# Resident last residual tile, early x prefetch into the K/V rings, and rebalanced statistics and merge schedules in a multi-core attention-plus-FFN kernel

A Trainium2 kernel in raw Bass for eight cores, reviewed for correctness before it was run.

## The reference

~~~python
import numpy as np
import jax
import jax.numpy as jnp
def _softmax(x, axis=-1):
    return jax.nn.softmax(x, axis=axis)
def _gelu(x):
    return jax.nn.gelu(x, approximate=True)
def _silu(x):
    return jax.nn.silu(x)
def _sigmoid(x):
    return jax.nn.sigmoid(x)
def _layernorm(x, axis=-1, eps=1e-5):
    m = jnp.mean(x, axis=axis, keepdims=True)
    v = jnp.var(x, axis=axis, keepdims=True)
    return (x - m) / jnp.sqrt(v + eps)
def _scatter_add(tgt, idx, src, axis=0):
    return tgt.at[idx].add(src)
def _segment_sum(src, seg, n):
    return jax.ops.segment_sum(src, seg, n)
kernel_name = 'mk_sandwich_d1_jaxref_1024_84814b'
def setup_inputs(seed: int = 0):
    np.random.seed(seed)
    _w = jnp.asarray
    def _L0_attn_setup():
        import jax, jax.numpy as jnp
        import numpy as np
        HIDDEN = 1024
        HEADS = 16
        HEAD_DIM = HIDDEN // HEADS
        SCALE = HEAD_DIM ** (-0.5)
        EPS = 1e-06
        key = jax.random.key(seed)
        k1, k2, k3, k4, k5 = jax.random.split(key, 5)
        B, S = (2, 2048)
        std = HIDDEN ** (-0.5)
        return {'x': jax.random.normal(k1, (B, S, HIDDEN), dtype=jnp.float32), 'Wq': jax.random.normal(k2, (HIDDEN, HIDDEN), dtype=jnp.float32) * std, 'Wk': jax.random.normal(k3, (HIDDEN, HIDDEN), dtype=jnp.float32) * std, 'Wv': jax.random.normal(k4, (HIDDEN, HIDDEN), dtype=jnp.float32) * std, 'Wo': jax.random.normal(k5, (HIDDEN, HIDDEN), dtype=jnp.float32) * std}
    _L0_attn_in = _L0_attn_setup()
    def _L0_ffn_setup():
        import jax, jax.numpy as jnp
        import numpy as np
        D_IN, D_HID = (1024, 4096)
        def _ternary(key, shape):
            return jax.random.randint(key, shape, -1, 2).astype(jnp.float32)
        def _tlin(x, w, s):
            return jnp.einsum('bsi,oi->bso', x, w) * s
        key = jax.random.key(seed)
        ks = jax.random.split(key, 12)
        inv = lambda fan: 1.0 / np.sqrt(fan).astype(np.float32)
        return {'x': jax.random.normal(ks[0], (4, 2048, D_IN), dtype=jnp.float32), 'w1_w': _ternary(ks[1], (D_HID, D_IN)), 'w1_s': jax.random.uniform(ks[2], (D_HID,), dtype=jnp.float32) * inv(D_IN), 'w2_w': _ternary(ks[3], (D_HID, D_IN)), 'w2_s': jax.random.uniform(ks[4], (D_HID,), dtype=jnp.float32) * inv(D_IN), 'h1_w': _ternary(ks[5], (D_HID, D_HID)), 'h1_s': jax.random.uniform(ks[6], (D_HID,), dtype=jnp.float32) * inv(D_HID), 'h2_w': _ternary(ks[7], (D_HID, D_HID)), 'h2_s': jax.random.uniform(ks[8], (D_HID,), dtype=jnp.float32) * inv(D_HID), 'w3_w': _ternary(ks[9], (D_IN, D_HID)), 'w3_s': jax.random.uniform(ks[10], (D_IN,), dtype=jnp.float32) * inv(D_HID)}
    _L0_ffn_in = _L0_ffn_setup()
    _d = {
        "L0_attn_x": _L0_attn_in["x"],
        "L0_attn_Wq": _L0_attn_in["Wq"],
        "L0_attn_Wk": _L0_attn_in["Wk"],
        "L0_attn_Wv": _L0_attn_in["Wv"],
        "L0_attn_Wo": _L0_attn_in["Wo"],
        "L0_ffn_w1_w": _L0_ffn_in["w1_w"],
        "L0_ffn_w1_s": _L0_ffn_in["w1_s"],
        "L0_ffn_w2_w": _L0_ffn_in["w2_w"],
        "L0_ffn_w2_s": _L0_ffn_in["w2_s"],
        "L0_ffn_h1_w": _L0_ffn_in["h1_w"],
        "L0_ffn_h1_s": _L0_ffn_in["h1_s"],
        "L0_ffn_h2_w": _L0_ffn_in["h2_w"],
        "L0_ffn_h2_s": _L0_ffn_in["h2_s"],
        "L0_ffn_w3_w": _L0_ffn_in["w3_w"],
        "L0_ffn_w3_s": _L0_ffn_in["w3_s"],
    }
    _x0 = _d["L0_attn_x"]
    _d["L0_attn_x"] = jax.random.normal(jax.random.fold_in(jax.random.key(seed), 1), (2, 8192, 1024), dtype=_x0.dtype)
    del _x0
    return _d
def reference(L0_attn_x, L0_attn_Wq, L0_attn_Wk, L0_attn_Wv, L0_attn_Wo, L0_ffn_w1_w, L0_ffn_w1_s, L0_ffn_w2_w, L0_ffn_w2_s, L0_ffn_h1_w, L0_ffn_h1_s, L0_ffn_h2_w, L0_ffn_h2_s, L0_ffn_w3_w, L0_ffn_w3_s):
    def _L0_attn_ref(x, Wq, Wk, Wv, Wo):
        import jax, jax.numpy as jnp
        import numpy as np
        HIDDEN = 1024
        HEADS = 16
        HEAD_DIM = HIDDEN // HEADS
        SCALE = HEAD_DIM ** (-0.5)
        EPS = 1e-06
        B, S, H = x.shape
        def proj(W):
            y = jnp.einsum('bsh,oh->bso', x, W)
            return y.reshape(B, S, HEADS, HEAD_DIM).transpose(0, 2, 1, 3)
        q, k, v = (proj(Wq), proj(Wk), proj(Wv))
        scores = jnp.einsum('bhqd,bhkd->bhqk', q, k) * SCALE
        w = jax.nn.sigmoid(scores)
        w = w / (w.sum(axis=-1, keepdims=True) + EPS)
        out = jnp.einsum('bhqk,bhkd->bhqd', w, v)
        out = out.transpose(0, 2, 1, 3).reshape(B, S, H)
        return jnp.einsum('bsh,oh->bso', out, Wo)
    def _L0_ffn_ref(x, w1_w, w1_s, w2_w, w2_s, h1_w, h1_s, h2_w, h2_s, w3_w, w3_s):
        import jax, jax.numpy as jnp
        import numpy as np
        D_IN, D_HID = (1024, 4096)
        def _ternary(key, shape):
            return jax.random.randint(key, shape, -1, 2).astype(jnp.float32)
        def _tlin(x, w, s):
            return jnp.einsum('bsi,oi->bso', x, w) * s
        h = jax.nn.silu(_tlin(x, w1_w, w1_s)) * _tlin(x, w2_w, w2_s)
        h = jax.nn.gelu(_tlin(h, h1_w, h1_s), approximate=False)
        h = jax.nn.gelu(_tlin(h, h2_w, h2_s), approximate=False)
        return _tlin(h, w3_w, w3_s)
    x = L0_attn_x
    x = x + _layernorm(_L0_attn_ref(_layernorm(x, axis=-1), L0_attn_Wq, L0_attn_Wk, L0_attn_Wv, L0_attn_Wo), axis=-1)
    x = x + _layernorm(_L0_ffn_ref(_layernorm(x, axis=-1), L0_ffn_w1_w, L0_ffn_w1_s, L0_ffn_w2_w, L0_ffn_w2_s, L0_ffn_h1_w, L0_ffn_h1_s, L0_ffn_h2_w, L0_ffn_h2_s, L0_ffn_w3_w, L0_ffn_w3_s), axis=-1)
    return x
~~~

## The kernel before

This version passed the check below.

Parts that the change does not touch are left out, as marked.

~~~python
import numpy as np
from contextlib import ExitStack
import concourse.bass as bass
import concourse.mybir as mybir
from concourse.bass_utils import run_bass_kernel_spmd
F32 = mybir.dt.float32
BF16 = mybir.dt.bfloat16
AF = mybir.ActivationFunctionType
ALU = mybir.AluOpType
D, NH, DH, NCD, DHID, NCH = 1024, 16, 64, 8, 4096, 32
S_ALL, T_OWN = 8192, 2048
QT = 512
NQT = T_OWN // QT
BLK = 512
NBLK = S_ALL // BLK
NKC = S_ALL // 128
CK = 1024
NCK = S_ALL // CK
EPS_LN = 1e-5
EPS_ATT = 1e-6
ATT_SCALE = DH ** -0.5
INV_SQRT2 = 0.7071067811865476
WO0, W12_0, H1_0, H2_0, W3_0, NWB = 0, 2, 18, 50, 82, 90
ENGS = ("pe", "act", "dve", "sy", "gp")
class Item:
    def __init__(self, cost, fn, blk=None, last=False):
        self.w, self.fn, self.blk, self.last = cost, fn, blk, last
class Builder:
# ... lines 29 to 34 left out
    def sem(self, name):
        self.sems[name] = self.ctx.enter_context(self.nc.semaphore(name))
        self.cnt[name] = 0
        return name
    def emit(self, eng, fn, waits=(), inc=None, n=1):
# ... lines 40 to 54 left out
        return (inc, self.cnt[inc])
    def dma(self, eng, dst, src, sem, waits=()):
        return self.emit(eng, lambda e: e.dma_start(dst, src), waits, inc=sem, n=16)
    def act(self, out, in_, func, waits, **more):
        return self.emit("act", lambda e: e.activation(out, in_, func, **more), waits)
    def now(self, *engs):
        return [(s, self.cnt[s]) for s in engs if self.cnt[s] > 0]
    def put_off(self, ticks, fn):
        self.steps.append((self.ticks + ticks, fn))
    def tick(self):
# ... lines 65 to 73 left out
    def tensors(self):
        nc = self.nc
        def din(n, s):
            return nc.dram_tensor(n, s, F32, kind="ExternalInput").ap()
        self.xT = din("xT", [NBLK, 128, NCD * BLK])
        self.xr = din("xr", [NKC, 128, D])
        self.wqkv = {n: din(n, [128, NCD * D]) for n in ("wq", "wk", "wv")}
        self.wb = din("wb", [NWB, 128, 4096])
        self.s1, self.s2 = din("s1", [128, NCH]), din("s2", [128, NCH])
        self.hs1, self.hs2 = din("hs1", [128, NCH]), din("hs2", [128, NCH])
        self.s3 = din("s3", [128, NCD])
        self.ident = din("ident", [128, 128])
        self.out = nc.dram_tensor("out", [NQT, NCD, 128, QT], F32, kind="ExternalOutput").ap()
        self.K_sc = nc.dram_tensor("K_sc", [NCD, 128, S_ALL], BF16).ap()
        self.V_sc = nc.dram_tensor("V_sc", [NCD, 128, S_ALL], BF16).ap()
        self.Q_sc = nc.dram_tensor("Q_sc", [NQT, NCD, 128, QT], BF16).ap()
        self.y1_sc = nc.dram_tensor("y1_sc", [NQT, NCD, 128, QT], F32).ap()
        self.slab = self.ctx.enter_context(nc.sbuf_tensor("slab", [128, 207 * 1024], mybir.dt.uint8))
        self.base = nc.sbuf_base - 207 * 1024
        P = self.place
# ... lines 94 to 107 left out
        def sm(name, cols, dtype=F32):
            nonlocal small
            t = P(name, cols, dtype, small)
            small += -(-cols * (4 if dtype == F32 else 2) // 32) * 32 / 1024
            return t
        self.onesb = sm("onesb", 128, BF16)
        self.onesf = sm("onesf", 128)
        self.idt = sm("idt", 128)
        self.rk, self.rv = sm("rk", NKC), sm("rv", NKC)
        self.s1b, self.s2b = sm("s1b", NCH), sm("s2b", NCH)
        self.hs1b, self.hs2b = sm("hs1b", NCH), sm("hs2b", NCH)
        self.he1, self.he2 = sm("he1", NCH), sm("he2", NCH)
        self.hh1, self.hh2 = sm("hh1", NCH), sm("hh2", NCH)
        self.s3b = sm("s3b", 8)
        self.epsl = sm("epsl", 8)
# ... lines 123 to 139 left out
        self.Rb = P("Rb", QT, F32, b + 161)
        self.stgB = P("stgB", NCD * D, F32, b + 88)
        self.stgA = P("stgA", NCD * D, F32, b + 120)
        self.io = [P(f"io{i}", QT, F32, b + 2 * i) for i in range(4)]
        self.y1b = P("y1b", NCD * QT, BF16, b + 8)
        self.ln2 = P("ln2", NCD * QT, BF16, b + 8)
        self.wring = [P(f"wring{i}", 4096, BF16, b + 16 + 8 * i) for i in range(3)]
        self.tmp = [P(f"tmp{i}", QT, F32, b + 40 + 2 * i) for i in range(4)]
        self.asq = P("asq", NCD * 2 * QT, BF16, b + 48)
        self.y1 = P("y1", NCD * QT, F32, b + 48)
        self.kring = [P(f"kring{i}", CK, BF16, b + 64 + 2 * i) for i in range(4)]
        self.fb1 = P("fb1", NCH * QT, BF16, b + 72)
        self.fb2 = P("fb2", NCH * QT, BF16, b + 104)
        self.f = P("f", NCD * QT, BF16, b + 104)
        self.fsq = P("fsq", NCD * QT, BF16, b + 112)
        self.tmp += [P(f"tmp{i}", QT, F32, b + 136 + 2 * (i - 4)) for i in (4, 5)]
        self.y1sq = [P(f"y1sq{i}", QT, BF16, b + (140 + i if i < 4 else 156 + i)) for i in range(NCD)]
        self.vring = [P(f"vring{i}", CK, BF16, b + 144 + 2 * i) for i in range(4)]
        self.lnm = [P(f"lnm{i}", QT, F32, b + 152 + 2 * i) for i in range(2)]
        self.lnr = [P(f"lnr{i}", QT, F32, b + 156 + 2 * i) for i in range(2)]
        self.rsx = P("rsx", QT, F32, b + 154)
        self.qst8 = [P(f"qst8_{i}", QT, BF16, 12 + i) for i in range(8)]
        ps = lambda n, c: self.ctx.enter_context(nc.psum_tensor(n, [128, c], F32))
        self.psS = ps("psS", 2048)
        self.psO = ps("psO", 512)
        self.psF = [ps(f"psF{i}", 512) for i in range(3)]
    def semaphores(self):
        names = ["pe", "act", "dve", "gp", "ld_c", "ld_wf0", "ld_wf1", "ld_wf2", "ld_wf3", "ld_wv0", "ld_wv1", "ld_wv2",
                 "ld_wv3", "ld_wq0", "ld_wq1", "ld_wq2", "ld_wq3",
                 "ld_x0", "ld_x1", "ld_r0", "ld_r1", "ld_w0", "ld_w1", "ld_w2",
                 "ld_k0", "ld_k1", "ld_k2", "ld_k3", "ld_v0", "ld_v1", "ld_v2", "ld_v3", "ld_q0", "ld_q1",
                 "ld_i0", "ld_i1", "ld_i2", "ld_i3", "st_k0", "st_k1", "st_v0", "st_v1", "st_q0", "st_q1", "st_q2", "st_q3", "st_q4", "st_q5", "st_q6", "st_q7", "st_y",
                 "st_o0", "st_o1", "st_o2", "st_o3"]
        for s in names:
            self.sem(s)
    def bank(self):
        i = self.fq.pop(0)
        return i, self.f_free[i]
    def give(self, i, waits):
        self.f_free[i] = list(waits)
        self.fq.append(i)
    def tslot(self):
        i = self.tn % 6
        self.tn += 1
        return i, self.t_free[i]
    def start(self):
        E = self.emit
# ... lines 187 to 193 left out
        quarter = [slice(i * 2 * D, (i + 1) * 2 * D) for i in range(4)]
        toks["wk"] = [self.dma("sy", self.stgA[:, sl], self.wqkv["wk"][:, sl], f"ld_wf{i}")
                      for i, sl in enumerate(quarter)]
        self.rfree = [[], []]
        self.xr_tok = {}
        toks["wv"] = [self.dma("sy", self.stgB[:, sl], self.wqkv["wv"][:, sl], f"ld_wv{i}")
                      for i, sl in enumerate(quarter)]
        for t in range(2):
            self.load_r(t)
        for src, dst in ((self.s1, self.s1b), (self.s2, self.s2b), (self.hs1, self.hs1b),
                         (self.hs2, self.hs2b), (self.ident, self.idt)):
            self.dma("sy", dst[:], src, "ld_c")
        self.c_ok = [self.dma("sy", self.s3b[:], self.s3, "ld_c")]
        self.w_ok["wk"] = self.fold(self.stgA, self.wbf["wk"], toks["wk"], 0)
        toks["wq"] = [self.dma("sy", self.stgA[:, sl], self.wqkv["wq"][:, sl], f"ld_wq{i}", self.w_ok["wk"])
                      for i, sl in enumerate(quarter)]
        self.load_x(1, toks["wv"][-1:])
        items = self.proj_items(0)
        for it in items[:4]:
            it.fn()
        self.w_ok["wv"] = self.fold(self.stgB, self.wbf["wv"], toks["wv"], 1)
        for i, it in enumerate(items[4:8]):
            self.stats_tile(i)
            it.fn()
        self.stats_rows(0, 4)
        self.vfree = [list(self.w_ok["wv"]), list(self.w_ok["wv"])]
        for i, it in enumerate(items[8:16]):
            it.fn()
            if i % 2:
                self.stats_tile(4 + i // 2)
            if i == 3:
                self.w_ok["wq"] = self.fold(self.stgA, self.wbf["wq"], toks["wq"], 0)
        for i, it in enumerate(items[16:]):
            it.fn()
            if i % 2 and i < 8:
                self.stats_tile(8 + i // 2)
        self.stats_rows(4, 12)
# ... lines 231 to 251 left out
    def load_x(self, b, waits=()):
        p = b % 2
        src = self.xT[b if b < NBLK else b - NBLK + 2]
        self.xtok[b] = self.dma("gp", self.xTb[p][:], src, f"ld_x{p}", self.xfree[p] + list(waits))
    def load_r(self, t):
        p = t % 2
        self.xr_tok[t] = self.dma("sy", self.xrb[p][:], self.xr[t], f"ld_r{p}", self.rfree[p])
    def stats_tile(self, t):
        p = t % 2
        E = self.emit
# ... lines 262 to 276 left out
    def proj_items(self, pos):
        E = self.emit
        p = pos % 2
        b = pos if pos < NBLK else pos - NBLK + 2
        items = []
        x = self.xTb[p]
        def k_item(oc):
# ... lines 284 to 293 left out
            if oc == NCD - 1:
                self.k_ok[b] = [d]
                dst = bass.AP(self.K_sc.tensor, b * BLK, [[S_ALL, 128], [128 * S_ALL, NCD], [1, BLK]])
                src = bass.AP(self.kblk[p], 0, [[NCD * BLK, 128], [BLK, NCD], [1, BLK]])
                self.k_st[b] = self.dma("sy", dst, src, f"st_k{p}", [d])
        def v_item(tk, oh):
            bk, fw = self.bank()
# ... lines 301 to 372 left out
    def att_batch(self, kt, koff, k_w, vt, voff, v_w, q_ap, q_w, kcg, first, last, add, done, evac=None,
                  rs=None):
        E = self.emit
# ... lines 376 to 428 left out
    def adds(self, dst, fresh):
        def add(wt, sig):
            E = self.emit
# ... lines 432 to 437 left out
    def normalise(self, hp, sums, s_w, o_src, o_w, more=None):
        E = self.emit
# ... lines 440 to 474 left out
    def att0_block(self, b):
        E = self.emit
        p = b % 2
        end = b == NBLK - 1
        for hp in range(NCD):
# ... lines 480 to 499 left out
            def finish(t, hp, dst, on_pe, o, plus):
# ... lines 501 to 512 left out
                if on_pe:
                    r = E("dve", lambda e: e.scalar_tensor_tensor(self.rec[:], self.psF[bk][:], EPS_ATT, dst,
                                                                  ALU.add, ALU.add), [t] + self.rec_free)
                else:
                    r = E("dve", lambda e: e.tensor_scalar_add(self.rec[:], self.psF[bk][:], EPS_ATT),
                          [t2] + self.rec_free)
# ... lines 519 to 524 left out
            for g in range(2):
                if end and g == 0 and not on_pe:
                    a = self.act(self.rhi[:], dst, AF.Copy, self.rs_tok[hp] + self.rh_free)
                    d = E("dve", lambda e, dst=dst: e.tensor_tensor(self.rlo[:], dst, self.rhi[:], ALU.subtract),
                          [a] + self.rh_free)
                    self.hl_ok = [a, d]
                kc = b * 4 + g * 2
                add = None if on_pe or end else self.adds(dst, b == 0 and g == 0)
                t = self.att_batch(self.kblk[p], hp * BLK + g * 256, self.k_ok[b], self.vblk[p], hp * BLK + g * 256,
                                   self.v_ok[b], self.q0[:, hp * QT:(hp + 1) * QT], self.q0_ok, kc,
                                   g == 0, g == 1, add, done, evac if g == 1 else None,
                                   (g == 0, g == 1 and on_pe) if end else None)
                self.kfree[p] = [t, self.k_st[b]]
                yield
    def chunk_order(self):
        for q in range(1, NQT):
            for hp in range(NCD):
                for ck in range(NCK):
                    yield q, hp, ck
    def load_kv(self, kind):
# ... lines 545 to 549 left out
        s = n % 4
        ring, src, free = ((self.kring, self.K_sc, self.kr_free) if kind == "k" else
                           (self.vring, self.V_sc, self.vr_free))
        st = self.k_st if kind == "k" else self.v_st
        b1 = (ck + 1) * CK // BLK - 1
        w = free[s] + [st[b1], st[b1 - 1]]
        self.kv_tok[kind, n] = self.dma("sy", ring[s][:], src[hp, :, ck * CK:(ck + 1) * CK], f"ld_{kind}{s}", w)
    def load_q(self, n):
        if n >= (NQT - 1) * NCD:
            return
        q, hp = 1 + n // NCD, n % NCD
        self.q_tok[n] = self.dma("sy", self.qring[n % 2][:], self.Q_sc[q, hp], f"ld_q{n % 2}",
                                 self.qr_free[n % 2] + sum(self.qst_free, []))
    def att_rest(self, n_pe):
        n = 0
        for c, (q, hp, ck) in enumerate(self.chunks):
# ... lines 566 to 568 left out
            for g in range(4):
# ... lines 570 to 572 left out
                def done(t, d, c=c, s=s, g=g, last=last, hp=hp, acc=acc, qn=qn, close=(n == n_pe)):
# ... lines 574 to 577 left out
                    if g == 3:
                        self.vr_free[s] = [t]
                        self.load_kv("v")
                    if last:
                        a = self.act(self.otmp[:], self.psO[:], AF.Copy, [t] + self.otmp_free)
                        self.o_free = [a]
                        if qn == 0:
                            self.normalise(hp, acc[:], [d] + self.rsx_ok, self.otmp[:], [a], self.rsx[:])
                        else:
                            self.normalise(hp, acc[:], [d], self.otmp[:], [a])
                t = self.att_batch(self.kring[s], g * 256, [self.kv_tok["k", c]], self.vring[s], g * 256,
                                   [self.kv_tok["v", c]], self.qring[qn % 2][:], [self.q_tok[qn]], kc,
                                   first, last, None if on_pe else self.adds(acc[:], first or n == n_pe + 1), done,
                                   None, (first, n == n_pe))
                if g == 3:
                    self.kr_free[s] = [t]
                    self.load_kv("k")
                if last:
# ... lines 596 to 598 left out
    def load_w(self):
        if not self.w_order or not self.w_slots:
            return
        blk = self.w_order.pop(0)
        s = self.w_slots.pop(0)
        t = self.dma("gp", self.wring[s][:], self.wb[blk[1]], f"ld_w{s}", self.wr_free[s])
        self.w_at[blk] = (s, t)
    def w_use(self, blk):
# ... lines 607 to 613 left out
    def ln_items(self, a_of, sq_of, ready, k, lag, load):
        E = self.emit
        def sums():
# ... lines 617 to 625 left out
            t1 = E("pe", mm(sq_of, b1), ready() + w1)
            self.ln_pe = [t1]
            m, r = self.lnm[k], self.lnr[k]
            self.ln_ok[k] = None
# ... lines 630 to 637 left out
                st["d"] = d
            def rstd():
                a = self.act(r[:], r[:], AF.Ln, [st["d"]], bias=self.epsl[:, 0:1])
                a = self.act(r[:], r[:], AF.Exp, [a], scale=-0.5)
                self.ln_ok[k] = [a, st["d"]]
            if lag:
                self.put_off(lag, small)
            else:
                small()
            self.put_off(lag + 1, rstd)
            load()
        def all_steps():
            while self.ln_ok[k] is None:
                self.tick()
        self.ln_ready[k] = all_steps
        return [Item(16, sums)]
    def chain_items(self, q):
        E = self.emit
        items = []
        A = lambda c: self.asq[:, c * 1024: c * 1024 + 512]
        SQ = lambda c: self.asq[:, c * 1024 + 512: c * 1024 + 1024]
        def wo_item(oc):
            assert self.n_norm == NCD * (q + 1), (q, self.n_norm)
            blk = (q, WO0 + oc // 4)
            wt, ww = self.w_use(blk)
            bk, fw = self.bank()
            def mm(e):
                for ic in range(NCD):
                    i = e.matmul(self.psF[bk][:], wt[:, (oc % 4) * 1024 + ic * 128:(oc % 4) * 1024 + ic * 128 + 128],
                                 self.obuf[:, ic * QT:(ic + 1) * QT], start=(ic == 0), stop=(ic == NCD - 1))
                return i
            t = E("pe", mm, ww + self.ob_ok + fw)
            if oc % 4 == 3:
                self.w_done(blk)
            def out():
                a = self.act(A(oc), self.psF[bk][:], AF.Copy, [t] + self.asq_free)
                a = self.act(SQ(oc), self.psF[bk][:], AF.Square, [t])
                self.give(bk, [a])
                self.a_ok = [a]
            self.put_off(1, out)
            if oc == NCD - 1:
                self.ob_free = [t]
        for oc in range(NCD):
            items.append(Item(8, lambda oc=oc: wo_item(oc), (q, WO0 + oc // 4), oc % 4 == 3))
        xt_of = {}
        def load(c):
            if c < NCD:
                i = c % 4
                xt_of[c] = self.dma("sy", self.io[i][:], self.xT[q, :, c * QT:(c + 1) * QT], f"ld_i{i}",
                                    self.io_free[i])
        items += self.ln_items(A, SQ, lambda: self.a_ok, 0, 1, lambda: [load(c) for c in range(4)])
        def y_item(c):
            i = c % 4
            if c == 0:
                self.ln_ready[0]()
            xt = xt_of[c]
            ts, tw = self.tslot()
            tt = self.tmp[ts]
            y = self.y1[:, c * QT:(c + 1) * QT]
            d = E("dve", lambda e: e.tensor_sub(tt[:], A(c), self.lnm[0][:]), self.ln_ok[0] + tw)
            d = E("dve", lambda e: e.tensor_mul(tt[:], tt[:], self.lnr[0][:]), [d])
            d = E("dve", lambda e: e.tensor_add(y, tt[:], self.io[i][:]), [d, xt] + self.ln_pe)
            self.t_free[ts] = [d]
            self.io_free[i] = [d]
            self.mr_free[0] = [d]
            load(c + 4)
            self.y_st = self.dma("sy", self.y1_sc[q, c], y, "st_y", [d])
            def copies():
                a = self.act(self.y1b[:, c * QT:(c + 1) * QT], y, AF.Copy, [d] + self.w12_pe)
                a = self.act(self.y1sq[c][:], y, AF.Square, [d])
                self.y_ok[c] = [a]
            if c == 0:
                self.y_ok = {}
            self.put_off(1, copies)
        for c in range(NCD):
            items.append(Item(3, lambda c=c: y_item(c)))
        def all_y():
            while len(self.y_ok) < NCD:
                self.tick()
            return self.y_ok[NCD - 1]
        items += self.ln_items(lambda c: self.y1b[:, c * QT:(c + 1) * QT],
                               lambda c: self.y1sq[c][:], all_y, 0, 1, lambda: None)
        def l_item(c):
            if c == 0:
                self.ln_ready[0]()
            ts, tw = self.tslot()
            tt = self.tmp[ts]
            d = E("dve", lambda e: e.tensor_sub(tt[:], self.y1[:, c * QT:(c + 1) * QT], self.lnm[0][:]),
                  self.ln_ok[0] + tw)
            d = E("dve", lambda e: e.tensor_mul(self.ln2[:, c * QT:(c + 1) * QT], tt[:], self.lnr[0][:]),
                  [d] + self.ln_pe)
            self.t_free[ts] = [d]
            self.mr_free[0] = [d]
            self.l_ok = [d]
            self.asq_free = [d, self.y_st]
            self.y_all[q] = [self.y_st]
        for c in range(NCD):
            items.append(Item(2, lambda c=c: l_item(c)))
        return items
    def w12_items(self, q):
        E = self.emit
        def item(oc):
            blk = (q, W12_0 + oc // 2)
            wt, ww = self.w_use(blk)
            off = (oc % 2) * 2048
# ... lines 743 to 748 left out
                                     wt[:, off + k * 1024 + ic * 128: off + k * 1024 + ic * 128 + 128],
                                     self.ln2[:, ic * QT:(ic + 1) * QT], start=(ic == 0), stop=(ic == NCD - 1))
                    return i
                toks.append(E("pe", mm, ww + self.l_ok + bks[k][1]))
            if oc % 2 == 1:
                self.w_done(blk)
            s, sw = self.tslot()
            u, uw = self.tslot()
            ba, bb = bks[0][0], bks[1][0]
            a = self.act(self.tmp[s][:], self.psF[ba][:], AF.Sigmoid, [toks[0]] + sw, scale=self.s1b[:, oc:oc + 1])
            d = E("dve", lambda e: e.scalar_tensor_tensor(self.tmp[u][:], self.psF[ba][:], self.s1b[:, oc:oc + 1],
                                                          self.tmp[s][:], ALU.mult, ALU.mult), [a] + uw)
            self.t_free[s] = [d]
            self.give(ba, [d])
            d = E("dve", lambda e: e.scalar_tensor_tensor(
                self.fb1[:, oc * QT:(oc + 1) * QT], self.psF[bb][:], self.s2b[:, oc:oc + 1], self.tmp[u][:],
                ALU.mult, ALU.mult), [toks[1], d] + self.fb1_free)
            self.t_free[u] = [d]
            self.give(bb, [d])
            self.fb1_tok[oc] = [d]
            self.w12_pe = [toks[1]]
        return [Item(10, lambda oc=oc: item(oc), (q, W12_0 + oc // 2), oc % 2 == 1) for oc in range(NCH)]
    def h_items(self, q, which):
        E = self.emit
        base, src, dst, he, hh = ((H1_0, self.fb1, self.fb2, self.he1, self.hh1) if which == 1 else
                                  (H2_0, self.fb2, self.fb1, self.he2, self.hh2))
        items = []
        st = {}
        def item(oc, part):
            blk = (q, base + oc)
            wt, ww = self.w_use(blk)
            if part == 0:
                st["bk"], st["fw"] = self.bank()
            bk = st["bk"]
            rdy = (self.fb1_tok if which == 1 else self.fb2_tok)[part * 8 + 7]
            def mm(e):
                for ic in range(part * 8, part * 8 + 8):
                    i = e.matmul(self.psF[bk][:], wt[:, ic * 128:(ic + 1) * 128], src[:, ic * QT:(ic + 1) * QT],
                                 start=(ic == 0), stop=(ic == NCH - 1))
                return i
            t = E("pe", mm, ww + rdy + (st["fw"] if part == 0 else []))
            if part < 3:
                return
# ... lines 792 to 804 left out
            def scaled():
                u = hold["u"]
                w = self.fin_w if which == 1 else []
                a = self.act(dst[:, oc * QT:(oc + 1) * QT], self.tmp[u][:], AF.Copy, [hold["d"]] + w,
                             scale=hh[:, oc:oc + 1])
                self.t_free[u] = [a]
                (self.fb2_tok if which == 1 else self.fb1_tok)[oc] = [a]
            for k, fn in enumerate((erf, product, scaled)):
                self.put_off(k + 1, fn)
        for oc in range(NCH):
            for part in range(4):
                items.append(Item(8, lambda oc=oc, part=part: item(oc, part), (q, base + oc), part == 3))
        return items
    def w3_items(self, q):
        E = self.emit
        items = []
        st = {}
        def item(oc, part):
            blk = (q, W3_0 + oc)
            wt, ww = self.w_use(blk)
# ... lines 825 to 828 left out
            def mm(e):
                for ic in range(part * 8, part * 8 + 8):
                    i = e.matmul(self.psF[bk][:], wt[:, ic * 128:(ic + 1) * 128], self.fb1[:, ic * QT:(ic + 1) * QT],
                                 start=(ic == 0), stop=(ic == NCH - 1))
                return i
            t = E("pe", mm, ww + rdy + (st["fw"] if part == 0 else []))
            if part < 3:
                return
            self.w_done(blk)
            self.fb1_free = [t]
            self.f_ok = None
            def out():
                a = self.act(self.f[:, oc * QT:(oc + 1) * QT], self.psF[bk][:], AF.Copy, [t],
                             scale=self.s3b[:, oc:oc + 1])
                a = self.act(self.fsq[:, oc * QT:(oc + 1) * QT], self.psF[bk][:], AF.Square, [t],
                             scale=self.s3b[:, oc:oc + 1])
                self.give(bk, [a])
                self.f_ok = [a]
            self.put_off(1, out)
        for oc in range(NCD):
            for part in range(4):
                items.append(Item(8, lambda oc=oc, part=part: item(oc, part), (q, W3_0 + oc), part == 3))
        return items
    def final_items(self, q):
        E = self.emit
        F = lambda c: self.f[:, c * QT:(c + 1) * QT]
        yt_of = {}
        def load(c):
            if c < NCD:
                yt_of[c] = self.dma("sy", self.io[c % 4][:], self.y1_sc[q, c], f"ld_i{c % 4}",
                                    self.io_free[c % 4] + self.y_all[q])
        items = self.ln_items(F, lambda c: self.fsq[:, c * QT:(c + 1) * QT], lambda: self.f_ok, 1, 0,
                              lambda: [load(c) for c in range(4)])
        def item(c):
            i = c % 4
            if c == 0:
                self.ln_ready[1]()
            if c >= 2:
                load(c + 2)
            ts, tw = self.tslot()
            tt = self.tmp[ts]
            d = E("dve", lambda e: e.tensor_sub(tt[:], F(c), self.lnm[1][:]), self.ln_ok[1] + tw)
            d = E("dve", lambda e: e.tensor_mul(tt[:], tt[:], self.lnr[1][:]), [d])
            d = E("dve", lambda e: e.tensor_add(self.io[i][:], tt[:], self.io[i][:]), [d, yt_of[c]])
            self.t_free[ts] = [d]
            self.mr_free[1] = [d]
            self.io_free[i] = [self.dma("sy", self.out[q, c], self.io[i][:], f"st_o{i}", [d])]
            self.fin_w = [d] + self.ln_pe
        for c in range(NCD):
            items.append(Item(3, lambda c=c: item(c)))
        return items
    def merge(self, items, att, n):
        total = sum(i.w for i in items)
        done = made = 0
        for it in items:
            it.fn()
            done += it.w
            while made < n * done // total:
                next(att)
                made += 1
            self.tick()
    def build(self):
        self.tensors()
        self.semaphores()
        self.xtok, self.k_ok, self.v_ok, self.k_st, self.v_st = {}, {}, {}, {}, {}
        self.r_ok = {}
        self.pend, self.steps, self.ticks = None, [], 0
        self.ln_ready = [None, None]
        self.wn = self.tn = self.idn = self.n_norm = 0
        self.s_free, self.w_free, self.o_free = [[], []], [[], [], []], []
        self.t_free = [[] for _ in range(6)]
        self.rh_free = self.rec_free = self.otmp_free = self.ob_free = []
        self.acc_w = []
        self.kfree, self.vfree = [[], []], [[], []]
        self.rb_free, self.qst_free = [], [[] for _ in range(8)]
        self.rs_tok = {}
        self.dg_free = [[], []]
        self.w_ok = {}
        self.start()
        self.acc_w = self.w_ok["wv"] + self.w_ok["wq"]
        spans = {1: (2, 12, 28), 3: (4, 28, 44), 7: (4, 44, 64)}
        todo = []
        for b in range(1, NBLK):
            items = self.proj_items(b)
            if b in spans:
                n, t0, t1 = spans[b]
                todo = [list(range(t0, t1))[i::n] for i in range(n)]
                todo = [list(x) for x in np.array_split(np.arange(t0, t1), n)]
                rows = (t0, t1)
            if todo:
                part = todo.pop(0)
                st = [Item(1, lambda t=int(t): self.stats_tile(t)) for t in part]
                if not todo:
                    st.append(Item(1, lambda r=rows: self.stats_rows(*r)))
                out = []
                for i, it in enumerate(items):
                    out.append(it)
                    lo, hi = i * len(st) // len(items), (i + 1) * len(st) // len(items)
                    out += st[lo:hi]
                items = out
            self.merge(items, self.att0_block(b - 1), 16)
            if b == 12:
                self.chunks = list(self.chunk_order())
                self.kvn, self.kv_tok, self.q_tok = {"k": 0, "v": 0}, {}, {}
                self.kr_free = [self.rfree[0] + self.rfree[1] for _ in range(4)]
                self.vr_free = [list(self.w_ok["wq"]) for _ in range(4)]
                self.qr_free = [[], []]
                for _ in range(4):
                    self.load_kv("k")
                    self.load_kv("v")
                self.load_q(0)
                self.load_q(1)
        pd = self.now("pe")
        self.wr_free = [list(pd) for _ in range(3)]
        self.w_slots, self.w_at = [0, 1, 2], {}
        chain = [self.chain_items(q) for q in range(NQT)]
        last = [self.final_items(q) for q in range(NQT)]
        spans = []
        cur = []
        for q in range(NQT):
            cur += self.mix(self.w12_items(q), last[q - 1] if q else [], 2) + self.h_items(q, 1)
            h2, w3 = self.h_items(q, 2), self.w3_items(q)
            if q == NQT - 1:
                cur += h2 + w3 + last[q]
                break
            wo, ln_a, ys, ln_b, ls = self.parts(chain[q + 1])
            cur += h2[:92]
            spans.append(cur)
            cur = h2[92:100] + wo[:4] + h2[100:104] + wo[4:] + h2[104:112] + ln_a
            cur += self.mix(h2[112:], ys, 2) + w3[:3] + ln_b + self.mix(w3[3:22], ls, 2) + w3[22:]
        spans.append(cur)
        order = []
        for it in chain[0] + sum(spans, []):
            if it.blk is not None and it.blk not in order:
                order.append(it.blk)
        self.w_order = order
        for _ in range(3):
            self.load_w()
        self.merge(self.proj_items(NBLK) + self.proj_items(NBLK + 1), self.att0_block(NBLK - 1), 16)
        n_pe = 22
        att = self.att_rest(n_pe)
        for _ in range(2):
            next(att)
        p0 = self.now("pe", "act", "dve") + [self.k_st[NBLK - 1], self.k_st[NBLK - 2],
                                             self.v_st[NBLK - 1], self.v_st[NBLK - 2]] + sum(self.qst_free, [])
        self.asq_free = list(p0)
        self.t_free = [list(p0) for _ in range(6)]
        self.io_free = [list(p0) for _ in range(4)]
        self.mr_free = [list(p0), list(p0)]
        self.fb1_free, self.fin_w, self.w12_pe = list(p0), list(p0), list(p0)
# ... lines 979 to 984 left out
        per = NKC // 2 * NCD
        for i, part in enumerate(spans):
            self.merge(part, att, per - n_pe if i == 0 else per if i < 3 else 0)
            if i < 3:
                self.put_off(1, self.att_close)
        assert not self.steps
        self.fin = [(s, self.cnt[s]) for s in self.cnt if self.cnt[s] > 0]
    def parts(self, chain):
        return chain[:8], chain[8:9], chain[9:17], chain[17:18], chain[18:]
    def mix(self, main, side, lead):
        out = list(main[:lead])
        n, k = len(main) - lead, 0
        for i, it in enumerate(main[lead:]):
            out.append(it)
            while k < len(side) * (i + 1) // n:
                out.append(side[k])
                k += 1
        return out
    def realize(self):
        fin = [(self.sems[s], v) for s, v in self.fin]
        with self.nc.Block() as blk:
# ... lines 1006 to 1017 left out
            @blk.sync
            def _(sy):
                for fn in self.streams["sy"]:
                    fn(sy)
                for h, v in fin:
                    sy.wait_ge(h, v)
            @blk.gpsimd
            def _(g):
# ... lines 1026 to 1033 left out
def lay_weights(inputs):
# ... lines 1035 to 1039 left out
    wo = blocks(f32("L0_attn_Wo"), NCD, NCD)
    w1 = blocks(f32("L0_ffn_w1_w"), NCD, NCH)
    w2 = blocks(f32("L0_ffn_w2_w"), NCD, NCH)
    wb = np.empty((NWB, 128, 4096), np.float32)
    for g in range(2):
        wb[WO0 + g] = wo[4 * g:4 * g + 4].transpose(1, 0, 2).reshape(128, 4096)
    for g in range(16):
        wb[W12_0 + g] = np.stack([w1[2 * g], w2[2 * g], w1[2 * g + 1], w2[2 * g + 1]], 1).reshape(128, 4096)
    wb[H1_0:H1_0 + 32] = blocks(f32("L0_ffn_h1_w"), NCH, NCH)
    wb[H2_0:H2_0 + 32] = blocks(f32("L0_ffn_h2_w"), NCH, NCH)
    wb[W3_0:W3_0 + 8] = blocks(f32("L0_ffn_w3_w"), NCH, NCD)
    col = lambda n, k: np.ascontiguousarray(f32(n).reshape(k, 128).T)
    return {
        "wq": proj(f32("L0_attn_Wq")), "wk": proj(f32("L0_attn_Wk")), "wv": proj(f32("L0_attn_Wv")), "wb": wb,
        "s1": col("L0_ffn_w1_s", NCH), "s2": col("L0_ffn_w2_s", NCH),
        "hs1": col("L0_ffn_h1_s", NCH), "hs2": col("L0_ffn_h2_s", NCH), "s3": col("L0_ffn_w3_s", NCD),
        "ident": np.eye(128, dtype=np.float32),
    }
def lay_inputs(inputs):
# ... lines 1059 to 1061 left out
    for c in range(8):
        b, q = c // 4, c % 4
        xc = np.roll(x[b], -q * T_OWN, axis=0)
        m = {"xT": np.ascontiguousarray(xc.reshape(NBLK, BLK, NCD, 128).transpose(0, 3, 2, 1)).reshape(
                 NBLK, 128, NCD * BLK),
             "xr": np.ascontiguousarray(xc).reshape(NKC, 128, D)}
# ... lines 1068 to 1081 left out
~~~

## The change

For the last query tile the attention residual `y1` stays in SBUF until the final layer norm, so it skips the round trip through `y1_sc`. Its x chunks are loaded early into the K and V ring slots, which attention no longer needs. The row statistics are spread evenly over blocks 1 to 13, two blocks per span except the last, each two-block span finishing just before the projection that uses it. Item weights and one deferral are retuned so that attention batches fall where the PE would otherwise wait.

~~~diff
--- before.py
+++ after.py
@@ -157,8 +157,9 @@
         self.vring = [P(f"vring{i}", CK, BF16, b + 144 + 2 * i) for i in range(4)]
         self.lnm = [P(f"lnm{i}", QT, F32, b + 152 + 2 * i) for i in range(2)]
         self.lnr = [P(f"lnr{i}", QT, F32, b + 156 + 2 * i) for i in range(2)]
         self.rsx = P("rsx", QT, F32, b + 154)
+        self.xs = [P(f"xs{i}", QT, F32, b + (64 if i < 4 else 136) + 2 * i) for i in range(NCD)]
         self.qst8 = [P(f"qst8_{i}", QT, BF16, 12 + i) for i in range(8)]
         ps = lambda n, c: self.ctx.enter_context(nc.psum_tensor(n, [128, c], F32))
         self.psS = ps("psS", 2048)
         self.psO = ps("psO", 512)
@@ -655,8 +656,20 @@
         E = self.emit
         items = []
         A = lambda c: self.asq[:, c * 1024: c * 1024 + 512]
         SQ = lambda c: self.asq[:, c * 1024 + 512: c * 1024 + 1024]
+        xt_of = {}
+        end = q == NQT - 1
+        xs = (lambda c: self.xs[c]) if end else (lambda c: self.io[c % 4])
+        def load_all():
+            for c in range(NCD):
+                xt_of[c] = self.dma("sy", self.xs[c][:], self.xT[q, :, c * QT:(c + 1) * QT],
+                                    f"ld_{'kv'[c // 4]}{c % 4}", self.kr_free[c % 4] + self.vr_free[c % 4])
+        def load(c):
+            if c < NCD and not end:
+                i = c % 4
+                xt_of[c] = self.dma("sy", self.io[i][:], self.xT[q, :, c * QT:(c + 1) * QT], f"ld_i{i}",
+                                    self.io_free[i])
         def wo_item(oc):
             assert self.n_norm == NCD * (q + 1), (q, self.n_norm)
             blk = (q, WO0 + oc // 4)
             wt, ww = self.w_use(blk)
@@ -666,8 +679,10 @@
                     i = e.matmul(self.psF[bk][:], wt[:, (oc % 4) * 1024 + ic * 128:(oc % 4) * 1024 + ic * 128 + 128],
                                  self.obuf[:, ic * QT:(ic + 1) * QT], start=(ic == 0), stop=(ic == NCD - 1))
                 return i
             t = E("pe", mm, ww + self.ob_ok + fw)
+            if oc == 0 and end:
+                load_all()
             if oc % 4 == 3:
                 self.w_done(blk)
             def out():
                 a = self.act(A(oc), self.psF[bk][:], AF.Copy, [t] + self.asq_free)
@@ -678,14 +693,8 @@
             if oc == NCD - 1:
                 self.ob_free = [t]
         for oc in range(NCD):
             items.append(Item(8, lambda oc=oc: wo_item(oc), (q, WO0 + oc // 4), oc % 4 == 3))
-        xt_of = {}
-        def load(c):
-            if c < NCD:
-                i = c % 4
-                xt_of[c] = self.dma("sy", self.io[i][:], self.xT[q, :, c * QT:(c + 1) * QT], f"ld_i{i}",
-                                    self.io_free[i])
         items += self.ln_items(A, SQ, lambda: self.a_ok, 0, 1, lambda: [load(c) for c in range(4)])
         def y_item(c):
             i = c % 4
             if c == 0:
@@ -695,21 +704,21 @@
             tt = self.tmp[ts]
             y = self.y1[:, c * QT:(c + 1) * QT]
             d = E("dve", lambda e: e.tensor_sub(tt[:], A(c), self.lnm[0][:]), self.ln_ok[0] + tw)
             d = E("dve", lambda e: e.tensor_mul(tt[:], tt[:], self.lnr[0][:]), [d])
-            d = E("dve", lambda e: e.tensor_add(y, tt[:], self.io[i][:]), [d, xt] + self.ln_pe)
+            d = E("dve", lambda e: e.tensor_add(y, tt[:], xs(c)[:]), [d, xt] + self.ln_pe)
             self.t_free[ts] = [d]
             self.io_free[i] = [d]
             self.mr_free[0] = [d]
             load(c + 4)
-            self.y_st = self.dma("sy", self.y1_sc[q, c], y, "st_y", [d])
+            self.y_st = d if end else self.dma("sy", self.y1_sc[q, c], y, "st_y", [d])
             def copies():
                 a = self.act(self.y1b[:, c * QT:(c + 1) * QT], y, AF.Copy, [d] + self.w12_pe)
                 a = self.act(self.y1sq[c][:], y, AF.Square, [d])
                 self.y_ok[c] = [a]
             if c == 0:
                 self.y_ok = {}
-            self.put_off(1, copies)
+            self.put_off(2, copies)
         for c in range(NCD):
             items.append(Item(3, lambda c=c: y_item(c)))
         def all_y():
             while len(self.y_ok) < NCD:
@@ -766,9 +775,9 @@
             self.t_free[u] = [d]
             self.give(bb, [d])
             self.fb1_tok[oc] = [d]
             self.w12_pe = [toks[1]]
-        return [Item(10, lambda oc=oc: item(oc), (q, W12_0 + oc // 2), oc % 2 == 1) for oc in range(NCH)]
+        return [Item(6, lambda oc=oc: item(oc), (q, W12_0 + oc // 2), oc % 2 == 1) for oc in range(NCH)]
     def h_items(self, q, which):
         E = self.emit
         base, src, dst, he, hh = ((H1_0, self.fb1, self.fb2, self.he1, self.hh1) if which == 1 else
                                   (H2_0, self.fb2, self.fb1, self.he2, self.hh2))
@@ -852,10 +861,11 @@
     def final_items(self, q):
         E = self.emit
         F = lambda c: self.f[:, c * QT:(c + 1) * QT]
         yt_of = {}
+        end = q == NQT - 1
         def load(c):
-            if c < NCD:
+            if c < NCD and not end:
                 yt_of[c] = self.dma("sy", self.io[c % 4][:], self.y1_sc[q, c], f"ld_i{c % 4}",
                                     self.io_free[c % 4] + self.y_all[q])
         items = self.ln_items(F, lambda c: self.fsq[:, c * QT:(c + 1) * QT], lambda: self.f_ok, 1, 0,
                               lambda: [load(c) for c in range(4)])
@@ -868,12 +878,13 @@
             ts, tw = self.tslot()
             tt = self.tmp[ts]
             d = E("dve", lambda e: e.tensor_sub(tt[:], F(c), self.lnm[1][:]), self.ln_ok[1] + tw)
             d = E("dve", lambda e: e.tensor_mul(tt[:], tt[:], self.lnr[1][:]), [d])
-            d = E("dve", lambda e: e.tensor_add(self.io[i][:], tt[:], self.io[i][:]), [d, yt_of[c]])
+            y = self.y1[:, c * QT:(c + 1) * QT] if end else self.io[i][:]
+            d = E("dve", lambda e: e.tensor_add(y, tt[:], y), [d] + ([] if end else [yt_of[c]]))
             self.t_free[ts] = [d]
             self.mr_free[1] = [d]
-            self.io_free[i] = [self.dma("sy", self.out[q, c], self.io[i][:], f"st_o{i}", [d])]
+            self.io_free[i] = [self.dma("sy", self.out[q, c], y, f"st_o{i}", [d])]
             self.fin_w = [d] + self.ln_pe
         for c in range(NCD):
             items.append(Item(3, lambda c=c: item(c)))
         return items
@@ -905,9 +916,10 @@
         self.dg_free = [[], []]
         self.w_ok = {}
         self.start()
         self.acc_w = self.w_ok["wv"] + self.w_ok["wq"]
-        spans = {1: (2, 12, 28), 3: (4, 28, 44), 7: (4, 44, 64)}
+        spans = {b: (2, 4 + 4 * (b + 1), 4 + 4 * (b + 3)) for b in range(1, 13, 2)}
+        spans[13] = (1, 60, 64)
         todo = []
         for b in range(1, NBLK):
             items = self.proj_items(b)
             if b in spans:
@@ -953,8 +965,10 @@
                 break
             wo, ln_a, ys, ln_b, ls = self.parts(chain[q + 1])
             cur += h2[:92]
             spans.append(cur)
+            for it in h2[100:] + w3[:24]:
+                it.w = 3
             cur = h2[92:100] + wo[:4] + h2[100:104] + wo[4:] + h2[104:112] + ln_a
             cur += self.mix(h2[112:], ys, 2) + w3[:3] + ln_b + self.mix(w3[3:22], ls, 2) + w3[22:]
         spans.append(cur)
         order = []
~~~

## The check

The check is the build for the chip, then a run in the instruction-level simulator with its race detector on. The run must end, and the outputs must be finite and agree with the reference within bounds. The ways it can end:

A. it passes
B. a data race: two accesses to the same memory (SBUF, PSUM or DRAM) that nothing orders, a PSUM bank conflict among them
C. a semaphore race: a wait that different increments can meet, or an increment or clear that is not ordered with a wait and can change what the wait sees
D. deadlock or hang: instructions wait on each other for ever, whether the build finds the cycle, the simulator stops, or the run times out
E. NaN or inf turns up in an output or on the way
F. wrong values: finite, but they differ from the reference by more than the check allows
G. a read of memory that was never written or still holds another tile's data, or an access out of bounds
H. the build refuses the kernel: no space, an operand or instruction that the hardware rules do not allow, or a check of the builder such as low-precision accumulation
I. the chip stops the program with an error

## The review, before the run

**Statistics spans against the ring prefetch (least trusted).**
- The new spans are (12,20), (20,28), (28,36), (36,44), (44,52) and (52,60), each over two blocks, plus `spans[13] = (1, 60, 64)`.
- Coverage is right. Block b needs tiles 4b to 4b+3, and every two-block span ends one block before its first use, the last span two blocks before.
- The old table ended with `7: (4, 44, 64)`, so the last statistics tile ran in block 10. Now tiles 56–59 run in block 12 and 60–63 in block 13.
- `if b == 12:` is unchanged. After that merge it sets `self.kr_free = [self.rfree[0] + self.rfree[1] for _ in range(4)]` and issues four `load_kv("k")`.
- K slots wait on `rfree` only if `kring` lies on the `xrb` buffers. Their placement is not shown, but the sizes agree: two fp32 tiles of 1024 columns are 8 KiB, and `kring` is 8 KiB at b+64..72.
- The V ring follows the same pattern. `vring` at b+144..152 lies inside `stgA` (b+120..152), and it waits on `w_ok["wq"]`, the last reader of `stgA`.
- When block 12 ends, `rfree` holds the readers of tiles 58 and 59. Tiles 60–63 are still to pass through `xrb`, and 60 and 61 have probably been prefetched already.
- The K loads wait for 58/59 and for old `k_st` tokens, which are long met. `load_r(60)` waits on the same `rfree[0]`. Two DMAs then write the same bytes with nothing between them, and `stats_tile(60)` reads there in block 13 with no order against the K load.
- K chunks could also be overwritten by tiles 62/63 before `att_rest` reads them.
- Both loads are issued from `sy`, but that does not help. The Trainium skill's DMA page says DMAs on one queue are not ordered without a wait on the completion semaphore.

**`io` buffers, a second hole.**
- Final tile 1 stores chunks 4–7 from `io[0..3]`, leaving the `st_o` tokens in `io_free`.
- Chain 3 used to wait on them in `load`. With `end`, `load` does nothing, yet `self.io_free[i] = [d]` still replaces the token.
- That `d` waits on `xt` from `ld_k`/`ld_v`, not on `st_o`. Final tile 2 then loads into `io[i]` with no ordering against the earlier store's read. In time they are far apart, but no semaphore orders them.

**`xs`.** Chunks 0–3 are exactly `kring` (b+64..72) and 4–7 exactly `vring` (b+144..152). `load_all` runs at `wo_item(0)`, after the `n_norm` assertion, so the last readers are in `kr_free + vr_free`. Each chunk has its own semaphore, whose earlier value PE has already consumed. Safe.

**Resident `y1`.** It shares b+48..64 with `asq`, which no later item writes. Chunk c covers only `A(c)` and `SQ(c)`, and the add waits `self.ln_pe`. The final in-place add is ordered after the ACT copies through the layer-norm chain. Safe.

**Semaphore counts.** In the last tile c and c+4 share `st_o{i}` in flight, but only the total in `fin` is awaited. `st_y` and `ld_c` already work that way. Safe.

**Weights and `put_off(2, copies)`.** Item order is unchanged. About 15 attention steps fall before the last `wo_item`, below the 32 per head pair, so the `n_norm` assertion holds. `all_y` ticks until all eight copies exist. Safe.

**Build, shapes, numerics.** No new operand form, PSUM bank or dtype appears. On a chip, corrupt statistics for tiles 60 and 61 would give wrong values.

Chances: A 6%, B 82%, C 2%, D 2%, E 2%, F 4%, G 1%, H 1%, I 0%.

Forecast: B

## The result

The version failed with a data race.

~~~text
RaceCondition: Single-core race (core 0)
WRITE(kring0_110) without proper synchronization with prior op WRITE(xrb0_80) that updates ld_r0 to 496, but this WRITE only waited on ld_r0 >= 480. Both are SDMA packets (numbered per (queue, engine) ring, over the whole run, in the order their producers registered them): prior is packets on HWDGE queue of SP (qSPDynamicHW) engines 0,1,2,3,4,5,6,7,8,9,10,11,12,13,14,15 (#111 on engine 0); current is packets on HWDGE queue of SP (qSPDynamicHW) engines 0,1,2,3,4,5,6,7,8,9,10,11,12,13,14,15 (#114 on engine 0): same ring (engine 0), but no packet from #111 up to (not including) #114 carries DMB o [cut]
Prior Instruction I-41730 :  SP DMACopy out=[dt.float32@xrb0_80_set:[[1024, 128], [1, 1024]]] in=[dt.float32@xr_set+7864320:[[1024, 128], [1, 1024]]] queue=qSPDynamicHW mode=Copy oob_is_err=True cce_op=AluOpType.bypass single_packet=False ant_dge_precooked=True  update:S[ld_r0]+=16
Current Instruction I-41737 :  SP DMACopy out=[dt.bfloat16@kring0_110_set:[[1024, 128], [1, 1024]]] in=[dt.bfloat16@K_sc_set:[[8192, 128], [1, 1024]]] queue=qSPDynamicHW mode=Copy oob_is_err=True cce_op=AluOpType.bypass single_packet=False ant_dge_precooked=True  update:S[ld_k0]+=16
~~~

## The repair

A later version passed the same check. Against the failing version:

~~~diff
--- before.py
+++ after.py
@@ -933,19 +933,19 @@
                 if not todo:
                     st.append(Item(1, lambda r=rows: self.stats_rows(*r)))
                 out = []
                 for i, it in enumerate(items):
                     out.append(it)
                     lo, hi = i * len(st) // len(items), (i + 1) * len(st) // len(items)
                     out += st[lo:hi]
                 items = out
             self.merge(items, self.att0_block(b - 1), 16)
-            if b == 12:
+            if b == 14:
                 self.chunks = list(self.chunk_order())
                 self.kvn, self.kv_tok, self.q_tok = {"k": 0, "v": 0}, {}, {}
                 self.kr_free = [self.rfree[0] + self.rfree[1] for _ in range(4)]
                 self.vr_free = [list(self.w_ok["wq"]) for _ in range(4)]
                 self.qr_free = [[], []]
                 for _ in range(4):
                     self.load_kv("k")
                     self.load_kv("v")
                 self.load_q(0)
~~~

## Why

The fault is a schedule change in `build` that one fixed trip number did not follow.

**What moved.** The old table ended with `7: (4, 44, 64)`, which splits twenty statistics tiles over blocks 7 to 10, the last five in block 10. The new lines are `spans = {b: (2, 4 + 4 * (b + 1), 4 + 4 * (b + 3)) for b in range(1, 13, 2)}` and `spans[13] = (1, 60, 64)`. For b = 11 the span is (52, 60): tiles 52–55 in block 11 and 56–59 in block 12. Tiles 60–63 follow in block 13.

**What stayed.** The line `if b == 12:` still ran after block 12's merge. It took `self.kr_free = [self.rfree[0] + self.rfree[1] for _ in range(4)]` and issued the first four K loads. The tool message shows that `kring0` and `xrb0` share bytes, so `rfree` serves as the release of the ring slot. That is sound only once no further tile will pass through `xrb`. In the old schedule this held at block 12; in the new one, four tiles were still to be read.

**The message in numbers.**
- `load_r(t)` uses slot `t % 2`, so `ld_r0` counts the even tiles at 16 each.
- 480 is 30 loads, the last of them tile 58. 496 is the 31st load, tile 60.
- The source offset agrees: 7864320 / (128 × 1024) = 60.
- So the prefetch of tile 60 into `xrb0` stands before the K load in the SP stream. The K load waited for the readers of tile 58, which implies `ld_r0` >= 480 and no more.
- Both are writes on the SP queue, packets #111 and #114 of the same ring. The detector says no barrier between them orders the two.

At least two more accesses collide in code order, beyond the pair that the message reports. `stats_tile(60)` in block 13 reads `xrb0`, and tile 62, the next even tile, is loaded over `kring0` while it holds a K chunk not used until `att_rest`. The message does not show these two; they are read from the code.

**The repair.** Its one changed line, `if b == 14:`, removes the cause. Block 13's merge has by then emitted tiles 60–63, so `rfree` holds the readers of the last tiles, and `kr_free` passes that wait to the K loads. This is a real ordering: each K load waits for the last reader of its bytes, and no tile load follows. It is not a silenced check. By the same reading `b == 13` would also remove this collision, because the `if` comes after that trip's merge (not run).

**What has nothing to do with it.** The repaired version keeps the rest of the change: `xs` and `load_all`, the resident `y1`, `put_off(2, copies)`, the item weights and the new spans. It passes, so none of these fails the check once the trip number is 14. The new spans fail with the old trip number and pass with the new one.

**Not settled.** The body of `stats_tile` is left out. That it prefetches two tiles ahead is inferred from the tile 60 load in the message, and the stop at tile 63 from the earlier version's pass.

## On a chip

It can do harm: nothing holds the K load until `stats_tile(60)` has read `xrb0`, so tile 60's statistics could be taken over K data. The Trainium skill's DMA page adds that two DMAs on one queue may finish their writes out of order unless the second waits for the first's completion, so which data the shared bytes end up with is not fixed either. By code order the later load of tile 62 would also replace all or part of a K chunk before attention reads it, giving wrong values with no error. This rests on that page and the code; no chip run is shown.

## The review in hindsight

The review named the fault and the letter. The deciding step was to lay the new spans beside the untouched `if b == 12:` and ask which tile `rfree` stood for then: "When block 12 ends, `rfree` holds the readers of tiles 58 and 59." Its "probably" about tile 60 was the honest word for the left-out prefetch, and 496 against 480 confirms it.

The second hole was a false alarm: "In time they are far apart, but no semaphore orders them." The repaired version keeps those lines and passes. The step not taken was to follow `d` further. It waits on `xt`, a `ld_k` or `ld_v` load issued from `sy` after the `st_o` stores, and all of these transfers span 128 partitions, hence 16 engines. By the Trainium skill's DMA page, a semaphore increment lands only after every earlier write from its engine, so the full count on `xt` implies that the store is done. Whether the detector used this route is not shown.

## What to carry to other kernels

When a change moves the last uses of a buffer along an unrolled loop, look for every hard-coded trip number at which another owner takes over the same bytes. A free list copied at one moment covers only the accesses emitted so far: work out which load it stands for, and whether a later load is already in flight or still to come. Two DMAs on SP's queue that write the same bytes need, between them, a wait that implies that the first has completed and, where a compute engine reads its data, that it has been read.
